# Two transformer layers with routed experts, attention and feed-forward blocks

A Trainium2 kernel in Tile, and a series of changes to it. Each change is traced through the code, then its result is given.

The kernel keeps 1,024 tokens of width 512 in `x_sb` as eight tiles of 128 and adds each block's result back into it. Many matrix products run as three float32r matmuls over operands that `split` cuts into a high and a low part. `ffn0` routes tokens to at most 47 slots of 128 rows and pipelines 8 shared-expert jobs and 47 slot jobs: `gather` fetches rows on GpSimd three jobs ahead, `load_gu` and `load_d` refill two-entry weight rings from the sync queue, and `add_slot` accumulates results into `y_rows` in DRAM. `attention0` breaks its work into small units for PSUM tiles and interleaves those of different token tiles. The framework derives every semaphore from the recorded reads and writes, and a tile's slot is released after its last access.

## The inputs

The reference program's inputs, by name, type and shape:

~~~text
L0_attn_hidden_states: float32 [1, 1024, 512]
L0_attn_w_qkv: float32 [768, 512]
L0_attn_b_qkv: float32 [768]
L0_attn_w_dense: float32 [512, 512]
L0_attn_b_dense: float32 [512]
L0_ffn_gate_w: float32 [16, 512]
L0_ffn_bias: float32 [16]
L0_ffn_Wg: float32 [16, 256, 512]
L0_ffn_Wu: float32 [16, 256, 512]
L0_ffn_Wd: float32 [16, 512, 256]
L0_ffn_Sg: float32 [256, 512]
L0_ffn_Su: float32 [256, 512]
L0_ffn_Sd: float32 [512, 256]
L1_attn_Wqkv: float32 [512, 384]
L1_attn_bqkv: float32 [384]
L1_attn_Wo: float32 [128, 512]
L1_attn_bo: float32 [512]
L1_ffn_up: float32 [16, 32, 128]
L1_ffn_down: float32 [16, 128, 32]
L1_ffn_perm: int32 [512]
~~~

## The kernel

This version passes the check below. Parts that the changes do not touch are left out, as marked.

~~~python
from contextlib import ExitStack, contextmanager, nullcontext
import concourse.bass as bass
import concourse.tile as tile
from concourse import mybir
from concourse.masks import make_identity
from concourse._compat import with_exitstack
F32 = mybir.dt.float32
F32R = mybir.dt.float32r
BF16 = mybir.dt.bfloat16
F16 = mybir.dt.float16
I32 = mybir.dt.int32
AF = mybir.ActivationFunctionType
ALU = mybir.AluOpType
AX = mybir.AxisListType
PSUM = bass.MemoryType.PSUM
DRAM = bass.MemoryType.DRAM
P = 128
NT = 8
S = NT * P
H = 512
KC = H // P
E = 16
I = 256
TOPK = 4
EPS = 1e-5
NEG = -3.0e38
SLOTS = 47
SW = 48
XW = H + E
# ... lines 30 to 53 left out
):
    nc = tc.nc
    const = ctx.enter_context(tc.tile_pool(name="const", bufs=1))
    small = ctx.enter_context(tc.tile_pool(name="small", bufs=4))
    xnp = ctx.enter_context(tc.tile_pool(name="xn", bufs=2))
    dram = ctx.enter_context(tc.tile_pool(name="dram", bufs=1, space=DRAM))
    psum = {}
    @contextmanager
    def psum_pools(**bufs):
        with ExitStack() as st:
            for tag, (banks, n) in bufs.items():
                pool = st.enter_context(tc.tile_pool(name="ps" + tag, bufs=n, space=PSUM))
                psum[tag] = (pool, banks)
            yield
    def ptile(tag):
        pool, banks = psum[tag]
        shape = [P, 512] if banks == 1 else [P, banks, 512]
        return pool.tile(shape, F32, tag="ps", name="p" + tag)
    def tile_a():
        return ptile("A")
    def tile_b():
        return ptile("B")
    def tile_c():
        return ptile("C")
    def split(hi, lo, src):
        nc.scalar.copy(hi, src)
        nc.vector.tensor_tensor(lo, src, hi.bitcast(F32), ALU.subtract)
    def product(out, terms):
        n = len(terms)
        for i, (ah, al, bh, bl) in enumerate(terms):
            nc.tensor.matmul(out, lhsT=ah, rhs=bh, start=(i == 0), stop=False)
            nc.tensor.matmul(out, lhsT=ah, rhs=bl, start=False, stop=False)
            nc.tensor.matmul(out, lhsT=al, rhs=bh, start=False, stop=(i == n - 1))
    x_sb = const.tile([P, NT, H], F32, name="x_sb")
# ... lines 88 to 91 left out
    ident = const.tile([P, P], F32, name="ident")
    make_identity(nc, ident)
    mhalf = const.tile([P, 1], F32, name="mhalf")
    nc.gpsimd.memset(mhalf, -0.5)
    def constant(shape, dtype, name):
        return const.tile(shape, dtype, name=name)
# ... lines 98 to 114 left out
    x_rows = dram.tile([S + P, XW], F32, name="x_rows")
    y_rows = dram.tile([S + P, H], F32, name="y_rows")
    def fill_constants():
        with tc.tile_pool(name="fill", bufs=1) as pool:
            wg_sb = pool.tile([P, KC, E], F32, name="wg_sb")
# ... lines 120 to 132 left out
            def count(tf, n, base=0, channel=0, step=1):
                ti = pool.tile([P, n], I32, name="count")
                nc.gpsimd.iota(ti, pattern=[[step, n]], base=base, channel_multiplier=channel)
                nc.gpsimd.tensor_copy(tf, ti)
# ... lines 137 to 151 left out
    early = early_stack.enter_context(tc.tile_pool(name="early", bufs=1))
    wqkv_h = early.tile([P, KC, 768], F32R, name="wqkv_h")
    wqkv_l = early.tile([P, KC, 768], F32R, name="wqkv_l")
    bqkv_sb = early.tile([P, 768], F32, name="bqkv_sb")
    wd_h = early.tile([P, KC, H], F32R, name="wd_h")
    wd_l = early.tile([P, KC, H], F32R, name="wd_l")
    bd_sb = early.tile([P, H], F32, name="bd_sb")
    cos_sb = early.tile([P, NT, 16], F32, name="cos_sb")
    sin_sb = early.tile([P, NT, 16], F32, name="sin_sb")
    def load_early(pool):
        for c in range(KC):
            for src, hi, lo in ((w_qkv, wqkv_h, wqkv_l), (w_dense, wd_h, wd_l)):
                n = src.shape[-1]
                raw = pool.tile([P, 768], F32, tag="raw", name="raw")
                nc.sync.dma_start(out=raw[:, :n], in_=src[:, c, :])
                split(hi[:, c, :], lo[:, c, :], raw[:, :n])
        nc.sync.dma_start(out=bqkv_sb, in_=b_qkv.partition_broadcast(P))
        nc.sync.dma_start(out=cos_sb, in_=cos_t)
        nc.sync.dma_start(out=sin_sb, in_=sin_t)
        nc.sync.dma_start(out=bd_sb, in_=b_dense.partition_broadcast(P))
    late = {}
    def load_late(pool):
        def new(name, shape, dtype=F32):
            late[name] = pool.tile(shape, dtype, name=name)
            return late[name]
        up_sb = new("up", [P, 4, 4, P])
        nc.gpsimd.memset(up_sb, 0.0)
        for j in range(4):
            rows = bass.ts(j, 32)
            nc.sync.dma_start(out=up_sb[rows, j], in_=up[rows])
        nc.sync.dma_start(out=new("down", [P, 16, 32]), in_=down)
        nc.sync.dma_start(out=new("w1", [P, KC, 384]), in_=w_qkv1)
        nc.sync.dma_start(out=new("bqk1", [P, 2]), in_=b_qk1)
        nc.sync.dma_start(out=new("bv1", [P, P]), in_=b_v1.partition_broadcast(P))
        nc.sync.dma_start(out=new("wo1", [P, H]), in_=w_o1)
        nc.sync.dma_start(out=new("bo1", [P, H]), in_=b_o1.partition_broadcast(P))
        pm = new("pm", [P, KC, H], F32R)
        pmt = new("pmt", [P, KC, H], F32R)
        with tc.tile_pool(name="perm", bufs=1) as pp:
            prow_i = pp.tile([P, H], I32, name="prow_i")
            pcol_i = pp.tile([P, KC], I32, name="pcol_i")
            nc.sync.dma_start(out=prow_i, in_=perm_row.partition_broadcast(P))
            nc.sync.dma_start(out=pcol_i, in_=perm_col)
            irow_i = pp.tile([P, H], I32, name="irow_i")
            icol_i = pp.tile([P, KC], I32, name="icol_i")
            nc.gpsimd.iota(irow_i, pattern=[[1, H]], base=0, channel_multiplier=0)
            nc.gpsimd.iota(icol_i, pattern=[[P, KC]], base=0, channel_multiplier=1)
            prow = pp.tile([P, H], F32, name="prow")
            pcol = pp.tile([P, KC], F32, name="pcol")
            irow = pp.tile([P, H], F32, name="irow")
            icol = pp.tile([P, KC], F32, name="icol")
            for dst, src in ((prow, prow_i), (pcol, pcol_i), (irow, irow_i), (icol, icol_i)):
                nc.vector.tensor_copy(dst, src)
            for c in range(KC):
                nc.vector.tensor_scalar(
                    pm[:, c, :], prow, icol[:, c : c + 1], None, ALU.is_equal
                )
                nc.vector.tensor_scalar(
                    pmt[:, c, :], irow, pcol[:, c : c + 1], None, ALU.is_equal
                )
    def layernorm(t):
        st = small.tile([P, 6], F32, tag="st", name="st")
        mv = small.tile([P, 2], F32, tag="mv", name="mv")
        rstd = small.tile([P, 1], F32, tag="rstd", name="rstd")
        nc.vector.bn_stats(st, x_sb[:, t, :])
        nc.vector.bn_aggr(mv, st)
        nc.vector.tensor_scalar_add(rstd, mv[:, 1:2], EPS)
        nc.gpsimd.tensor_tensor(rstd, rstd, mhalf, ALU.pow)
        xn = xnp.tile([P, H], F32, tag="xn", name="xn")
        nc.vector.tensor_scalar(
            xn, x_sb[:, t, :], mv[:, 0:1], rstd, ALU.subtract, ALU.mult
        )
        return xn
    def transpose_split(xn, hi, lo):
        ps = tile_c()
        for c in range(KC):
            nc.tensor.transpose(ps[:, bass.ts(c, P)], xn[:, bass.ts(c, P)], ident)
        split(hi, lo, ps.rearrange("p (c q) -> p c q", c=KC))
    def layernorm_all(pool, rows=None):
        xh = pool.tile([P, KC, S], F32R, name="xh")
        xl = pool.tile([P, KC, S], F32R, name="xl")
        for t in range(NT):
            tok = bass.ts(t, P)
            xn = layernorm(t)
            if rows is not None:
                nc.sync.dma_start(out=rows[tok, 0:H], in_=xn)
            transpose_split(xn, xh[:, :, tok], xl[:, :, tok])
        return xh, xl
    def ffn0(first_work, load_more):
        with ExitStack() as st:
            fp = st.enter_context(tc.tile_pool(name="f0", bufs=2))
            gp = st.enter_context(tc.tile_pool(name="f0g", bufs=1))
            st.enter_context(psum_pools(G=(1, 2), C=(1, 2), R=(1, 2), Y=(1, 2)))
            raw_gu = [gp.tile([P, 2048], F32, name=f"raw_gu{i}") for i in range(2)]
            raw_d = [gp.tile([P, 1024], F32, name=f"raw_d{i}") for i in range(2)]
            def split_gu(raw):
                wh = fp.tile([P, KC, 512], F32R, tag="wh", name="wh")
                wl = fp.tile([P, KC, 512], F32R, tag="wl", name="wl")
                for c in range(KC):
                    split(wh[:, c, :], wl[:, c, :], raw[:, bass.ts(c, 512)])
                return wh, wl
            xh, xl = layernorm_all(gp, x_rows)
            nc.sync.dma_start(out=raw_gu[1], in_=w_exp[E, :, 0:2048])
            nc.sync.dma_start(out=raw_d[1], in_=w_exp[E, :, 2048:3072])
            first_work()
            nc.sync.dma_start(
                out=y_rows.rearrange("(t p) h -> p t h", p=P),
                in_=zero[:, 0:H].unsqueeze(1).to_broadcast([P, NT + 1, H]),
# ... lines 260 to 262 left out
            rp = rs.enter_context(tc.tile_pool(name="f0r", bufs=1))
            scT = rp.tile([E, S], F32, name="scT")
# ... lines 265 to 278 left out
            sc = rp.tile(full, F32, name="sc")
# ... lines 280 to 283 left out
            def running(v, name):
                w = rp.tile(list(v.shape), F32, name=name)
                last_two = v.shape[1] * v.shape[2] if len(v.shape) == 3 else v.shape[1]
                flat = [x.rearrange("p t e -> p (t e)") if len(v.shape) == 3 else x for x in (v, w)]
                nc.vector.tensor_tensor_scan(
                    flat[1], starts.rearrange("p t e -> p (t e)")[:, 0:last_two], flat[0],
                    0.0, ALU.mult, ALU.add,
                )
                return w
            top = rp.tile([P, NT, 8], F32, name="top")
# ... lines 294 to 296 left out
            above = rp.tile(full, F32, name="above")
            equal = rp.tile(full, F32, name="equal")
            nc.vector.tensor_tensor(above, sc, fourth, ALU.is_gt)
            nc.vector.tensor_tensor(equal, sc, fourth, ALU.is_equal)
            room = rp.tile([P, NT], F32, name="room")
            nc.vector.tensor_reduce(room, above, AX.X, ALU.add)
            nc.vector.tensor_scalar(room, room, -1.0, float(TOPK), ALU.mult, ALU.add)
            nth = running(equal, "nth")
            nc.vector.tensor_tensor(nth, nth, room.unsqueeze(2).to_broadcast(full), ALU.is_le)
            nc.vector.tensor_mul(equal, equal, nth)
            nc.vector.tensor_add(above, above, equal)
            chosen = rp.tile([P, NT + 1, E], BF16, name="chosen")
# ... lines 309 to 311 left out
            nc.tensor.matmul(
                pc[:, 0 : (NT + 1) * E], lhsT=before,
                rhs=chosen.rearrange("p t e -> p (t e)"), start=True, stop=False,
            )
            for t in range(NT):
                nc.tensor.matmul(
                    pc[:, (t + 1) * E : (NT + 1) * E], lhsT=ones,
                    rhs=chosen[:, t : t + 1, :].to_broadcast([P, NT - t, E]),
                    start=False, stop=(t == NT - 1),
                )
            which = running(above, "which")
            nc.vector.tensor_mul(which, which, above)
            pick = rp.tile([P, NT, TOPK, E], F32, name="pick")
# ... lines 325 to 328 left out
            cw = rp.tile(full, F32, name="cw")
            den = rp.tile([P, NT], F32, name="den")
            nc.vector.tensor_mul(cw, above, sc)
            nc.vector.tensor_reduce(den, cw, AX.X, ALU.add)
            nc.vector.tensor_scalar_add(den, den, 1e-20)
            nc.vector.reciprocal(den, den)
            nc.vector.scalar_tensor_tensor(
                cw, cw, 0.5, den.unsqueeze(2).to_broadcast(full), ALU.mult, ALU.mult
            )
            nc.sync.dma_start(
                out=x_rows[0:S, H:XW].rearrange("(t p) e -> p t e", p=P), in_=cw
            )
            cnt_i = rp.tile([P, E], I32, name="cnt_i")
            n_slots = rp.tile([P, E], F32, name="n_slots")
# ... lines 343 to 346 left out
            first = rp.tile([P, E], F32, name="first")
            nc.vector.tensor_sub(first, upto, n_slots)
            expert_i = gp.tile([1, SW], I32, name="expert_i")
            fresh = gp.tile([1, SW], I32, name="fresh")
            last_i = gp.tile([1, 1], I32, name="last_i")
            is_expert = gp.tile([P, SW, E], F32, name="is_expert")
            slot_expert = rp.tile([P, SW], F32, name="slot_expert")
            def experts_of_slots():
                last = rp.tile([P, 1], F32, name="last")
                slot = rp.tile([P, SW], F32, name="slot")
                past = rp.tile([P, SW, E], F32, name="past")
                nc.vector.tensor_scalar_add(last, upto[:, E - 1 : E], -1.0)
                nc.vector.tensor_scalar(slot, slot_row, last, None, ALU.min)
                nc.vector.tensor_tensor(
                    past, upto.unsqueeze(1).to_broadcast([P, SW, E]),
                    slot.unsqueeze(2).to_broadcast([P, SW, E]), ALU.is_le,
                )
                nc.vector.tensor_reduce(slot_expert, past, AX.X, ALU.add)
                nc.vector.tensor_copy(expert_i, slot_expert[0:1])
                nc.vector.tensor_copy(last_i, last[0:1])
                nc.vector.memset(fresh, 1)
                nc.vector.tensor_tensor(
# ... lines 369 to 371 left out
            pos = rp.tile(full, F32, name="pos")
            nc.vector.scalar_tensor_tensor(
                pos, first.unsqueeze(1).to_broadcast(full), float(P),
                pc[:, 0 : NT * E].rearrange("p (t e) -> p t e", e=E), ALU.mult, ALU.add,
            )
            nc.vector.tensor_mul(pick, pick, pos.unsqueeze(2).to_broadcast([P, NT, TOPK, E]))
            row = rp.tile([P, NT, TOPK], F32, name="row")
            nc.vector.tensor_reduce(row, pick, AX.X, ALU.add)
            row_i = rp.tile([P, NT, TOPK], I32, name="row_i")
            part_i = rp.tile([P, NT, TOPK], I32, name="part_i")
            lo = rp.tile([P, NT, TOPK], F16, name="lo")
            hi = rp.tile([P, NT, TOPK], F16, name="hi")
            val = rp.tile([P, NT, TOPK], F16, name="val")
# ... lines 385 to 393 left out
            for t in range(NT):
                at = rp.tile([P, TOPK, P], F16, tag="at", name="at", bufs=2)
                of = rp.tile([P, TOPK, SW], F16, tag="of", name="of", bufs=2)
# ... lines 397 to 405 left out
                for k in range(TOPK):
                    nc.tensor.matmul(
                        pt[:, 0:SW], lhsT=at[:, k], rhs=of[:, k],
                        start=(t == 0 and k == 0), stop=(t == NT - 1 and k == TOPK - 1),
                    )
                if t == 1:
                    experts_of_slots()
            token = gp.tile([P, SW], I32, name="token")
            nc.vector.tensor_scalar(token, pt[:, 0:SW], pad_col, None, ALU.add)
            nc.vector.tensor_tensor(
                is_expert, slot_expert.unsqueeze(2).to_broadcast([P, SW, E]),
                expert_row.unsqueeze(1).to_broadcast([P, SW, E]), ALU.is_equal,
            )
            rs.close()
            sp = st.enter_context(tc.tile_pool(name="f0s", bufs=2))
            issued = {}
            def load(s, ring, lo, n, regs):
                issued[s] = nc.sync.dma_start(
                    out=ring[s % 2],
                    in_=w_exp[bass.ds(regs[0], 1), :, bass.ds(lo, n)].rearrange("o p f -> (o p) f"),
                    cond=(regs[1] > 0),
                )
            def load_gu(s):
                with tc.issue_after(issued[s - 2].ins) if s >= 2 else nullcontext():
                    e = nc.sync.value_load(expert_i[0:1, s : s + 1], min_val=0, max_val=E - 1)
                    f = nc.sync.value_load(fresh[0:1, s : s + 1], min_val=0, max_val=1)
                load(s, raw_gu, 0, 2048, (e, f))
                return e, f
            def load_d(s, e, f):
                load(s, raw_d, 2048, 1024, (e, f))
            def gather(s):
                g = sp.tile([P, XW], F32, tag="g", name="g", bufs=4)
                nc.gpsimd.indirect_dma_start(
                    g, None, x_rows[:, :],
                    bass.IndirectOffsetOnAxis(ap=token[:, s : s + 1], axis=0),
                )
                return g
            def transposed(g, s):
                ps = ptile("C")
                for c in range(KC):
                    nc.tensor.transpose(ps[:, bass.ts(c, P)], g[:, bass.ts(c, P)], ident)
                gh = sp.tile([P, KC, P], F32R, tag="gh", name="gh")
                gl = sp.tile([P, KC, P], F32R, tag="gl", name="gl")
                split(gh, gl, ps.rearrange("p (c q) -> p c q", c=KC))
                junk = sp.tile([P, E], F32, tag="junk", name="junk")
                w = sp.tile([P, 1], F32, tag="w", name="w", bufs=4)
                nc.vector.scalar_tensor_tensor(
                    junk, g[:, H:XW], 1.0, is_expert[:, s, :], ALU.mult, ALU.mult, accum_out=w
                )
                return gh, gl, w
            def gate_up(lh, ll, wts):
                pg = ptile("G")
                product(pg, [(lh[:, c, :], ll[:, c, :], wts[0][:, c, :], wts[1][:, c, :]) for c in range(KC)])
                sg = fp.tile([P, I], F32, tag="sg", name="sg")
                nc.scalar.activation(sg, pg[:, 0:I], AF.Silu)
                z = fp.tile([P, I], F32, tag="z", name="z")
                nc.vector.tensor_mul(z, sg, pg[:, I : 2 * I])
                return z
            def project(z, wd):
                pz = ptile("R")
                for ic in range(2):
                    nc.tensor.transpose(pz[:, bass.ts(ic, P)], z[:, bass.ts(ic, P)], ident)
                zT = fp.tile([P, I], F32, tag="zT", name="zT")
                nc.scalar.copy(zT, pz[:, 0:I])
                def finish():
                    py = ptile("Y")
                    for ic in range(2):
                        nc.tensor.matmul(
                            py, lhsT=zT[:, bass.ts(ic, P)], rhs=wd[:, bass.ts(ic, 512)],
                            start=(ic == 0), stop=(ic == 1),
                        )
                    return py
                return finish
            def add_shared(py, t):
                y = sp.tile([P, H], F32, tag="y", name="y", bufs=3)
                nc.scalar.mul(y, py, 0.5)
                nc.gpsimd.tensor_add(x_sb[:, t, :], x_sb[:, t, :], y)
            def add_slot(py, s, w):
                y = sp.tile([P, H], F32, tag="y", name="y", bufs=3)
                nc.scalar.activation(y, py, AF.Copy, scale=w)
                nc.gpsimd.indirect_dma_start(
                    y_rows[:, :], bass.IndirectOffsetOnAxis(ap=token[:, s : s + 1], axis=0),
                    y, None, compute_op=ALU.add,
                )
            jobs = [("t", t) for t in range(NT)] + [("s", s) for s in range(SLOTS)]
            n_jobs = len(jobs)
            gs, xs, zs, fin, regs = {}, {}, {}, {}, {}
            def rows_of(j):
                if j < n_jobs and jobs[j][0] == "s":
                    gs[j] = gather(jobs[j][1])
            def prepare(j):
                if j >= n_jobs:
                    return
                kind, i = jobs[j]
                if kind == "t":
                    xs[j] = (xh[:, :, bass.ts(i, P)], xl[:, :, bass.ts(i, P)], None, w_shared)
                else:
                    xs[j] = (*transposed(gs.pop(j), i), split_gu(raw_gu[i % 2]))
                    if i + 2 < SLOTS:
                        regs[i + 2] = load_gu(i + 2)
            for s in range(2):
                regs[s] = load_gu(s)
            load_d(0, *regs[0])
            rows_of(NT)
            rows_of(NT + 1)
            prepare(0)
            for j in range(n_jobs + 2):
                rows_of(j + 3)
                if j < n_jobs:
                    lh, ll, w, wts = xs[j]
                    zs[j] = gate_up(lh, ll, wts)
                prepare(j + 1)
                if 1 <= j <= n_jobs:
                    kind, i = jobs[j - 1]
                    fin[j - 1] = project(zs.pop(j - 1), raw_d[1] if kind == "t" else raw_d[i % 2])
                if j >= 2:
                    kind, i = jobs[j - 2]
                    py = fin.pop(j - 2)()
                    if kind == "t":
                        add_shared(py, i)
                        if i == NT - 1:
                            load_d(1, *regs[1])
                    else:
                        add_slot(py, i, xs[j - 2][2])
                        if i + 2 < SLOTS:
                            load_d(i + 2, *regs[i + 2])
                if j == NT + 2:
                    load_more(fp)
            for t in range(NT):
                g = sp.tile([P, H], F32, tag="y", name="back", bufs=3)
                nc.sync.dma_start(out=g, in_=y_rows[bass.ts(t, P), :])
                nc.vector.tensor_add(x_sb[:, t, :], x_sb[:, t, :], g)
    def attention0():
        with tc.tile_pool(name="a0", bufs=1) as ap1, tc.tile_pool(
            name="a0w", bufs=2
        ) as ap2, tc.tile_pool(name="a0p", bufs=8) as ap3, psum_pools(
            M=(1, 7), B=(1, 1)
        ):
            psum["C"] = psum["M"]
            psum["A"] = psum["M"]
            kz = ap1.tile([P, 2, 4, S], F32R, name="kz")
            nc.gpsimd.memset(kz.bitcast(F32), 0.0)
            va = ap1.tile([P, NT, 8, 32], F32, name="va")
            nc.gpsimd.memset(va, 1.0)
            qr = ap1.tile([P, NT, 32, 16], F32, name="qr")
            augs = [ap1.tile([P, 32, 64], F32R, name=f"aug{i}") for i in range(2)]
            kaug = ap1.tile([P, 8, 64], F32R, name="kaug")
            for aug in (*augs, kaug):
                nc.gpsimd.memset(aug[:, :, 48:64].bitcast(F32), 0.0)
            nc.gpsimd.memset(kaug[:, :, 48:50].bitcast(F32), 1.0)
            def prepare(t):
                state = {}
                tok = bass.ts(t, P)
                def norm():
                    state["xn"] = layernorm(t)
                    nc.gpsimd.tensor_add(x_sb[:, t, :], x_sb[:, t, :], bd_sb)
                def turn():
                    xh = ap2.tile([P, KC, P], F32R, tag="xh", name="xh", bufs=1)
                    xl = ap2.tile([P, KC, P], F32R, tag="xl", name="xl", bufs=1)
                    state["x"] = xh, xl
                    transpose_split(state["xn"], xh, xl)
                def qkv(dst, lo, n):
                    cols = bass.ds(lo, n)
                    xh, xl = state["x"]
                    product(dst[:, :n], [
                        (xh[:, c, :], xl[:, c, :], wqkv_h[:, c, cols], wqkv_l[:, c, cols])
                        for c in range(KC)
                    ])
                def rotated(v, n):
                    rot = ap2.tile([P, 32, 16], F32, tag="rot", name="rot", bufs=1)[:, 0:n]
                    half = [P, n, 8]
                    cos = cos_sb[:, t, :].unsqueeze(1).to_broadcast([P, n, 16])
                    sin_a = sin_sb[:, t, 0:8].unsqueeze(1).to_broadcast(half)
                    sin_b = sin_sb[:, t, 8:16].unsqueeze(1).to_broadcast(half)
                    nc.vector.tensor_mul(rot[:, :, 0:8], v[:, :, 8:16], sin_a)
                    nc.vector.tensor_mul(rot[:, :, 8:16], v[:, :, 0:8], sin_b)
                    nc.vector.tensor_mul(v, v, cos)
                    nc.vector.tensor_add(v, v, rot)
                def project_kv():
                    k = ap2.tile([P, 8, 16], F32, tag="k", name="k")
# ... lines 586 to 599 left out
                def project_q():
                    pq = tile_c()
                    qkv(pq, 0, 512)
                    q = qr[:, t]
                    nc.vector.tensor_add(q.rearrange("p g d -> p (g d)"), pq, bqkv_sb[:, 0:512])
                def rotate_q():
                    rotated(qr[:, t], 32)
                def keys():
                    pt = turned([kaug[:, 2 * i : 2 * i + 2, :] for i in range(4)])
                    for j in range(2):
                        rows = bass.ts(j, 64)
                        nc.scalar.copy(
                            kz[rows, j, :, tok],
                            pt[rows, :].rearrange("p (i q) -> p i q", i=4),
                        )
# ... lines 615 to 618 left out
            def turned(blocks):
                pt = tile_c().bitcast(F32R)
                for i, b in enumerate(blocks):
                    nc.tensor.transpose(pt[:, bass.ts(i, P)], b.rearrange("p j d -> p (j d)"), ident_r)
                return pt
            def queries(aug, qt, i):
                pt = turned([aug[:, 8 * i + 2 * r : 8 * i + 2 * r + 2, :] for r in range(4)])
                nc.scalar.copy(qt[:, i, :], pt)
            def maxima(t):
                state = {}
                aug = aug_of[t]
                n_keys = (t + 1) * P
                n_ch = 1 if n_keys <= 512 else 2
                nm = ap2.tile([P, 2, 32], F32, tag="nm", name="nm")
                def parts():
                    nc.gpsimd.memset(aug[:, :, 48:50].bitcast(F32), 0.0)
                    q = qr[:, t]
                    nc.scalar.copy(aug[:, :, 0:16], q)
                    hi = aug[:, :, 0:16].bitcast(F32)
                    nc.scalar.copy(aug[:, :, 16:32], hi)
                    nc.vector.tensor_sub(aug[:, :, 32:48], q, hi)
                def begin(i):
                    if i == 0:
                        state["qt"] = ap2.tile([P, 4, 512], F32R, tag="qt1", name="qt1", bufs=1)
                    queries(aug, state["qt"], i)
                def unit(i, r, j, ch):
                    n = min(512, n_keys - ch * 512)
                    diag = ch == n_ch - 1
                    pa = ptile("M")
                    nc.tensor.matmul(
                        pa[:, :n],
                        lhsT=state["qt"][:, i, bass.ts(r, P)],
                        rhs=kz[:, j, i, bass.ds(ch * 512, n)],
                        start=True,
                        stop=not diag,
                    )
                    if diag:
                        nc.tensor.matmul(
                            pa[:, n - P : n], lhsT=ident_b, rhs=cmask, start=False, stop=True
                        )
                    h = 8 * i + 2 * r + j
                    nc.vector.tensor_reduce(
                        nm[:, ch, h : h + 1], pa[:, :n], AX.X, ALU.max, negate=True
                    )
                def last():
                    if n_ch == 2:
                        nc.vector.tensor_tensor(nm[:, 0, :], nm[:, 0, :], nm[:, 1, :], ALU.min)
                    m = nm[:, 0, :].unsqueeze(2)
                    nc.vector.tensor_copy(aug[:, 0:32, 48:49], m)
                    nc.vector.tensor_sub(
                        aug[:, 0:32, 49:50], m, aug[:, 0:32, 48:49].bitcast(F32)
                    )
                units = []
                for i in range(4):
                    units.append((0.5, lambda i=i: begin(i)))
                    for r in range(4):
                        for j in range(2):
                            for ch in range(n_ch):
                                n = min(512, n_keys - ch * 512)
                                units.append((
                                    0.07 + n / 960.0, lambda i=i, r=r, j=j, ch=ch: unit(i, r, j, ch)
                                ))
                for i in range(3):
                    at = 1 + (i + 1) * (1 + 8 * n_ch) - 1
                    units.insert(at - 4, units.pop(at))
                return [(1.0, parts), *units, (0.3, last)]
            def attend(t):
                state = {}
                aug = aug_of[t]
                cn = ap2.tile([P, 2, 4, 4, 16], F32, tag="cn", name="cn")
                def begin(i):
                    if i == 0:
                        state["qt"] = ap2.tile([P, 4, 512], F32R, tag="qt2", name="qt2")
                    queries(aug, state["qt"], i)
                def scores(s, kt, j4):
                    i, j = 2 * s + j4 // 2, j4 % 2
                    pa = tile_a()
                    nc.tensor.matmul(
                        pa, lhsT=kz[:, j, i, bass.ts(kt, P)], rhs=state["qt"][:, i, :],
                        start=True, stop=True,
                    )
                    pt = ap3.tile([P, 512], F32, tag="pt", name="pt")
                    nc.scalar.activation(pt, pa, AF.Exp, scale=1.0 / 16.0)
                    if kt == t:
                        v = pt.rearrange("p (r q) -> p r q", q=P)
                        nc.gpsimd.affine_select(
                            out=v, in_=v, pattern=[[0, 4], [1, P]], compare_op=ALU.is_ge,
                            fill=0.0, base=0, channel_multiplier=-1,
                        )
                    state[s, kt, j4] = pt
                def values(s, kt):
                    if kt == 0:
                        state[s] = tile_b()
                    for j in range(4):
                        nc.tensor.matmul(
                            state[s][bass.ts(j, 32), :],
                            lhsT=va[:, kt, 4 * s + j, :],
                            rhs=state.pop((s, kt, j)),
                            start=(kt == 0),
                            stop=(kt == t),
                        )
                def leave(s):
                    state["ct", s] = ap2.tile([P, 512], F32, tag="ct", name="ct", bufs=2)
                    nc.scalar.copy(state["ct", s], state[s])
                def turn(s):
# ... lines 724 to 728 left out
                    rs = small.tile([P, 16], F32, tag="rs", name="rs")
# ... lines 730 to 735 left out
                def turn_all():
                    flat = cn.rearrange("p s r j d -> p (s r j d)")
                    ch = ap2.tile([P, KC, P], F32R, tag="ch", name="ch", bufs=1)
                    cl = ap2.tile([P, KC, P], F32R, tag="cl", name="cl", bufs=1)
                    state["c"] = ch, cl
                    transpose_split(flat, ch, cl)
                def dense():
                    ch, cl = state["c"]
                    po = tile_c()
                    product(po, [
                        (ch[:, c, :], cl[:, c, :], wd_h[:, c, :], wd_l[:, c, :]) for c in range(KC)
                    ])
                    nc.vector.tensor_add(x_sb[:, t, :], x_sb[:, t, :], po)
                steps = [(s, kt) for s in range(2) for kt in range(t + 1)]
                units = [(0.5, lambda: begin(0)), (0.5, lambda: begin(1))]
                for n, (s, kt) in enumerate(steps):
                    before_ = steps[n - 1] if n else None
                    for j in range(4):
                        units.append((0.5, lambda s=s, kt=kt, j=j: scores(s, kt, j)))
                        if j == 1 and before_:
                            units.append((0.9, lambda b=before_: values(*b)))
                            if before_ == (0, t):
                                units.append((0.1, lambda: leave(0)))
                    if n == 0:
                        units += [(0.5, lambda: begin(2)), (0.5, lambda: begin(3))]
                    if n == t + 2 or (t == 0 and n == 1):
                        units.append((0.7, lambda: turn(0)))
                tail = [
# ... lines 764 to 767 left out
            def spread(a, b):
                both = []
                for w in (a, b):
                    total, done = sum(c for c, _ in w), 0.0
                    for c, u in w:
                        both.append(((done + c / 2) / total, len(both), c, u))
                        done += c
                return [(c, u) for _, _, c, u in sorted(both, key=lambda x: x[:2])]
            def run(units):
                for _, u in units:
                    u()
            order = [1, 3, 5, 7, 6, 4, 2, 0]
            aug_of = {t: augs[i % 2] for i, t in enumerate(order)}
            run([*prepare(0), *prepare(1)])
            run(spread(maxima(order[0]), [*prepare(2), *prepare(3)]))
            ready = 4
            tail = []
            for i, t in enumerate(order):
                body, nxt = attend(t)
                for at, u in zip((2, 3, 7, 12, 17), tail):
                    body.insert(at, u)
                side = maxima(order[i + 1]) if i + 1 < NT else []
                more = []
                if i + 2 < NT:
                    while ready <= order[i + 2]:
                        more += prepare(ready)
                        ready += 1
                if more:
# ... lines 796 to 800 left out
    def ffn1(final):
        ov = out.rearrange("(t p) h -> p t h", p=P)
        with tc.tile_pool(name="f1", bufs=2) as fp, tc.tile_pool(name="f1g", bufs=4) as gp, tc.tile_pool(name="f1x", bufs=1) as gx, psum_pools(A=(2, 2), B=(1, 2), C=(1, 2)):
            xh, xl = layernorm_all(gx)
            def permuted(n):
                xp = fp.tile([P, 4, 512], F32, tag="xp", name="xp")
# ... lines 807 to 819 left out
            def up_gelu(xp, i):
                gs = []
                for pair in range(2):
# ... lines 823 to 828 left out
                    g = gp.tile([P, 2, 512], F32, tag="g", name="g")
                    nc.scalar.activation(g, pa, AF.Gelu)
                    gs.append(g)
                return gs
            def down_t(gs, i, yT):
                pb = tile_b()
                for j in range(4):
                    nc.tensor.matmul(
                        pb[bass.ts(j, 32), :],
                        lhsT=late["down"][:, i * 4 + j, :],
                        rhs=gs[j // 2][:, j % 2, :],
                        start=True,
                        stop=True,
                    )
                split(yT[0][:, i, :], yT[1][:, i, :], pb)
# ... lines 844 to 858 left out
            xps = [permuted(0), permuted(1)]
            waiting = None
            for n in range(2):
                yT = [
                    fp.tile([P, 4, 512], F32R, tag=f"yT{part}", name=f"yT{part}")
                    for part in range(2)
                ]
                for i in range(4):
                    gs = up_gelu(xps[n], i)
                    if waiting is not None:
                        down_t(*waiting)
                        if i == 0:
                            unpermuted(waiting[2], n - 1)
                    waiting = (gs, i, yT)
            down_t(*waiting)
            unpermuted(waiting[2], 1)
    def attention1():
        scale = 1.0 / float(P) ** 0.5
        with tc.tile_pool(name="a1", bufs=1) as ap1, tc.tile_pool(name="a1w", bufs=2) as ap2, psum_pools(A=(2, 2), B=(1, 2), C=(1, 2)):
            qkT = ap1.tile([P, 2, S], F32, name="qkT")
            v = ap1.tile([P, NT, P], F32, name="v")
            w1_h = ap1.tile([P, KC, 384], F32R, name="w1_h")
            w1_l = ap1.tile([P, KC, 384], F32R, name="w1_l")
            split(w1_h, w1_l, late["w1"])
            rs = ap1.tile([P, NT], F32, name="rs")
# ... lines 884 to 910 left out
            def probabilities(t):
# ... lines 912 to 917 left out
                nm = small.tile([P, 1], F32, tag="nm1", name="nm1")
                nc.vector.tensor_reduce(nm, pa, AX.XY, ALU.max, negate=True)
                nc.vector.tensor_scalar_mul(nm, nm, scale)
                pr = ap2.tile([P, 2, 512], F32, tag="pr", name="pr")
                sm = small.tile([P, 1], F32, tag="sm1", name="sm1")
# ... lines 923 to 925 left out
            def transposed(pr, pT, tt):
                for n in range(2):
                    ps = tile_c()
                    for k in range(4):
                        nc.tensor.transpose(ps[:, bass.ts(k, P)], pr[:, n, bass.ts(k, P)], ident)
                    nc.any.tensor_copy(
                        pT[:, n * 4 : n * 4 + 4, bass.ts(tt, P)],
                        ps.rearrange("p (k q) -> p k q", k=4),
                    )
            def project(pT, n):
                pb = tile_b()
                for kt in range(NT):
                    nc.tensor.matmul(
                        pb, lhsT=v[:, kt, :], rhs=pT[:, kt, :],
                        start=(kt == 0), stop=(kt == NT - 1),
                    )
                oT = ap2.tile([P, 512], F32, tag="oT", name="oT")
                nc.scalar.copy(oT, pb)
                for tt in range(4):
                    t = n * 4 + tt
                    po = tile_b()
                    nc.tensor.matmul(po, lhsT=oT[:, bass.ts(tt, P)], rhs=late["wo1"], start=True, stop=True)
                    nc.vector.scalar_tensor_tensor(
                        x_sb[:, t, :], po, rs[:, t : t + 1], x_sb[:, t, :], ALU.mult, ALU.add
                    )
            pr = probabilities(0)
            for n in range(2):
                pT = ap2.tile([P, NT, 512], F32, tag="pT", name="pT")
# ... lines 954 to 962 left out
    late_pool = ctx.enter_context(tc.tile_pool(name="late", bufs=1))
# ... lines 964 to 967 left out
def kernel(**inputs):
# ... lines 969 to 972 left out
    def chunks(w):
        return w.reshape(-1, P, w.shape[-1]).transpose(1, 0, 2)
    def rows_last(w):
        wt = np.swapaxes(w, -1, -2)
        wt = wt.reshape(*wt.shape[:-2], -1, P, wt.shape[-1])
        wt = np.swapaxes(wt, -2, -3)
        return wt.reshape(*wt.shape[:-2], -1)
    def expert(gate, up, down):
        gu = [rows_last(a["L0_ffn_" + n]) for n in (gate, up)]
        gu = np.stack([w.reshape(*w.shape[:-1], KC, I) for w in gu], axis=-2)
        return np.concatenate([gu.reshape(*gu.shape[:-3], -1), rows_last(a["L0_ffn_" + down])], axis=-1)
    w_exp = np.concatenate([expert("Wg", "Wu", "Wd"), expert("Sg", "Su", "Sd")[None]])
    def by_head(w):
        w = w.reshape(4, 2, 6, 16, -1)
        q = w[:, :, 0:4].transpose(0, 2, 1, 3, 4).reshape(512, -1)
        return np.concatenate([q, w[:, :, 4].reshape(128, -1), w[:, :, 5].reshape(128, -1)])
# ... lines 989 to 1017 left out
    args = [
        nc.dram_tensor(k, v.shape, mybir.dt.from_np(v.dtype), kind="ExternalInput").ap()
        for k, v in arrays.items()
    ]
    args.append(nc.dram_tensor("out_0_dram", (S, H), F32, kind="ExternalOutput").ap())
# ... lines 1023 to 1027 left out
~~~

## The check

Each version is built for the chip and then run in the instruction-level simulator with its race detector on. The run must end, and the outputs must be finite and agree with the reference within bounds. A version can fail by a data race (a PSUM bank conflict among them), a semaphore race, a deadlock, NaN or inf, wrong values, a read of memory that it has not written, or a refusal by the build. The simulator fills memory that was never written with NaN and refuses most reads of bytes that still belong to an earlier tile. Tile gives a tile its slot at its first write; tiles of one tag take their slots in the order in which the code first writes them, while other ready work may be reordered; a deadlock over slots is found when the kernel is built.

## Change 1, to the kernel above

~~~diff
--- before.py
+++ after.py
@@ -420,13 +420,15 @@
             sp = st.enter_context(tc.tile_pool(name="f0s", bufs=2))
             issued = {}
             def load(s, ring, lo, n, regs):
-                issued[s] = nc.sync.dma_start(
+                ins = nc.sync.dma_start(
                     out=ring[s % 2],
                     in_=w_exp[bass.ds(regs[0], 1), :, bass.ds(lo, n)].rearrange("o p f -> (o p) f"),
                     cond=(regs[1] > 0),
                 )
+                issued[s] = nc.cur_bb, ins.ins
             def load_gu(s):
-                with tc.issue_after(issued[s - 2].ins) if s >= 2 else nullcontext():
+                block, ins = issued.get(s - 2, (None, None))
+                with tc.issue_after(ins) if block is nc.cur_bb else nullcontext():
                     e = nc.sync.value_load(expert_i[0:1, s : s + 1], min_val=0, max_val=E - 1)
                     f = nc.sync.value_load(fresh[0:1, s : s + 1], min_val=0, max_val=1)
                 load(s, raw_gu, 0, 2048, (e, f))
@@ -509,28 +511,45 @@
             rows_of(NT)
             rows_of(NT + 1)
             prepare(0)
-            for j in range(n_jobs + 2):
-                rows_of(j + 3)
-                if j < n_jobs:
+            def middle(j):
+                kind, i = jobs[j]
+                fin[j] = project(zs.pop(j), raw_d[1] if kind == "t" else raw_d[i % 2])
+            def end(j):
+                kind, i = jobs[j]
+                py = fin.pop(j)()
+                if kind == "t":
+                    add_shared(py, i)
+                    if i == NT - 1:
+                        load_d(1, *regs[1])
+                else:
+                    add_slot(py, i, xs[j][2])
+                    if i + 2 < SLOTS:
+                        load_d(i + 2, *regs[i + 2])
+            def work(jobs_now):
+                for j in jobs_now:
+                    rows_of(j + 3)
                     lh, ll, w, wts = xs[j]
                     zs[j] = gate_up(lh, ll, wts)
-                prepare(j + 1)
-                if 1 <= j <= n_jobs:
-                    kind, i = jobs[j - 1]
-                    fin[j - 1] = project(zs.pop(j - 1), raw_d[1] if kind == "t" else raw_d[i % 2])
-                if j >= 2:
-                    kind, i = jobs[j - 2]
-                    py = fin.pop(j - 2)()
-                    if kind == "t":
-                        add_shared(py, i)
-                        if i == NT - 1:
-                            load_d(1, *regs[1])
-                    else:
-                        add_slot(py, i, xs[j - 2][2])
-                        if i + 2 < SLOTS:
-                            load_d(i + 2, *regs[i + 2])
-                if j == NT + 2:
-                    load_more(fp)
+                    prepare(j + 1)
+                    if j - 1 in zs:
+                        middle(j - 1)
+                    if j - 2 in fin:
+                        end(j - 2)
+                    if j == NT + 2:
+                        load_more(fp)
+                middle(j)
+                if j - 1 in fin:
+                    end(j - 1)
+                end(j)
+            bounds = [NT + s for s in (0, *range(32, SLOTS, 3), SLOTS)]
+            work(range(0, bounds[1]))
+            last_slot = nc.values_load(last_i[0:1, 0:1], min_val=0, max_val=SLOTS - 1)
+            def work_from(k):
+                if k + 1 < len(bounds):
+                    with tc.If(last_slot >= bounds[k] - NT):
+                        work(range(bounds[k], bounds[k + 1]))
+                        work_from(k + 1)
+            work_from(1)
             for t in range(NT):
                 g = sp.tile([P, H], F32, tag="y", name="back", bufs=3)
                 nc.sync.dma_start(out=g, in_=y_rows[bass.ts(t, P), :])
~~~

The change stops the slot pipeline at slot 32, drains it there, and runs the remaining slots in groups of three inside nested `tc.If` blocks that compare `last_slot` with each group's first slot. Two things are to be checked: whether `g` tiles gathered in one block are right and free their slots when read only in the nested block, and whether `regs` values stay valid across blocks.

`gather` draws `g` from four buffers; iteration j gathers job j + 3, and `prepare(j + 1)` reads job j + 1. `work(range(0, bounds[1]))` ends at j = 39, with slots 33 and 34 gathered but unread. The first `tc.If` reads both, but a conditional block is scheduled as one unit, so a tile of the enclosing block is released only after the whole block, nested blocks included. Inside it jobs 40 to 42 gather slots 35, 36 and 37; `prepare(43)` reads 35 there, and its buffer goes to 37.

At the second `tc.If` the four buffers hold slots 33, 34, 36 and 37. Its first statement, `rows_of(46)`, needs a fifth. Slots 36 and 37 are released after this block, 33 and 34 after the first block, which contains it. The block waits for its own end.

`wh`, `wl`, `gh` and `gl`, two buffers each, are also held, by jobs 40 and 43, but the code asks for them later, in `prepare(44)`. `regs` are in order: `prepare(43)` sets `regs[37]` in the block enclosing `end(43)`.

Verdict: it deadlocks.

Result: the version deadlocked.

~~~text
DeadlockException: Deadlock detected!
Tile g_3576 (needed by I-3575, BassTileConditionalBlock from kernel.py::549) is waiting for a slot of tag 'g' (without tag= or offset=, a tile's tag is its name) of pool 'f0s' (bufs=4); all of that tag's slots are held by g_3157, g_3233, g_3409, g_3476.
If the tiles on a line above must be live at the same time, raise bufs= for their tag or give some of them another tag.
  line 1042, in kernel: with tile.TileContext(nc) as tc:
~~~

## Change 2, to the kernel above

~~~diff
--- before.py
+++ after.py
@@ -420,21 +420,23 @@
             sp = st.enter_context(tc.tile_pool(name="f0s", bufs=2))
             issued = {}
             def load(s, ring, lo, n, regs):
-                issued[s] = nc.sync.dma_start(
+                ins = nc.sync.dma_start(
                     out=ring[s % 2],
                     in_=w_exp[bass.ds(regs[0], 1), :, bass.ds(lo, n)].rearrange("o p f -> (o p) f"),
                     cond=(regs[1] > 0),
                 )
+                issued[s] = nc.cur_bb, ins.ins
             def load_gu(s):
-                with tc.issue_after(issued[s - 2].ins) if s >= 2 else nullcontext():
+                block, ins = issued.get(s - 2, (None, None))
+                with tc.issue_after(ins) if block is nc.cur_bb else nullcontext():
                     e = nc.sync.value_load(expert_i[0:1, s : s + 1], min_val=0, max_val=E - 1)
                     f = nc.sync.value_load(fresh[0:1, s : s + 1], min_val=0, max_val=1)
                 load(s, raw_gu, 0, 2048, (e, f))
                 return e, f
             def load_d(s, e, f):
                 load(s, raw_d, 2048, 1024, (e, f))
-            def gather(s):
-                g = sp.tile([P, XW], F32, tag="g", name="g", bufs=4)
+            def gather(s, tag="g", bufs=4):
+                g = sp.tile([P, XW], F32, tag=tag, name="g", bufs=bufs)
                 nc.gpsimd.indirect_dma_start(
                     g, None, x_rows[:, :],
                     bass.IndirectOffsetOnAxis(ap=token[:, s : s + 1], axis=0),
@@ -506,31 +508,53 @@
             for s in range(2):
                 regs[s] = load_gu(s)
             load_d(0, *regs[0])
-            rows_of(NT)
-            rows_of(NT + 1)
             prepare(0)
-            for j in range(n_jobs + 2):
-                rows_of(j + 3)
-                if j < n_jobs:
+            def middle(j):
+                kind, i = jobs[j]
+                fin[j] = project(zs.pop(j), raw_d[1] if kind == "t" else raw_d[i % 2])
+            def end(j):
+                kind, i = jobs[j]
+                py = fin.pop(j)()
+                if kind == "t":
+                    add_shared(py, i)
+                    if i == NT - 1:
+                        load_d(1, *regs[1])
+                else:
+                    add_slot(py, i, xs[j][2])
+                    if i + 2 < SLOTS:
+                        load_d(i + 2, *regs[i + 2])
+            def work(jobs_now, ahead):
+                for j in jobs_now:
+                    if ahead and j + 3 in jobs_now:
+                        rows_of(j + 3)
+                    if j not in xs:
+                        prepare(j)
                     lh, ll, w, wts = xs[j]
                     zs[j] = gate_up(lh, ll, wts)
-                prepare(j + 1)
-                if 1 <= j <= n_jobs:
-                    kind, i = jobs[j - 1]
-                    fin[j - 1] = project(zs.pop(j - 1), raw_d[1] if kind == "t" else raw_d[i % 2])
-                if j >= 2:
-                    kind, i = jobs[j - 2]
-                    py = fin.pop(j - 2)()
-                    if kind == "t":
-                        add_shared(py, i)
-                        if i == NT - 1:
-                            load_d(1, *regs[1])
-                    else:
-                        add_slot(py, i, xs[j - 2][2])
-                        if i + 2 < SLOTS:
-                            load_d(i + 2, *regs[i + 2])
-                if j == NT + 2:
-                    load_more(fp)
+                    if j + 1 in jobs_now:
+                        prepare(j + 1)
+                    if j - 1 in zs:
+                        middle(j - 1)
+                    if j - 2 in fin:
+                        end(j - 2)
+                    if j == NT + 2:
+                        load_more(fp)
+                middle(j)
+                if j - 1 in fin:
+                    end(j - 1)
+                end(j)
+            groups = [range(NT + s, NT + min(s + 3, SLOTS)) for s in range(32, SLOTS, 3)]
+            def rows_of_group(k):
+                if k < len(groups):
+                    for j in groups[k]:
+                        gs[j] = gather(j - NT)
+            work(range(0, NT + 32), True)
+            last_slot = nc.values_load(last_i[0:1, 0:1], min_val=0, max_val=SLOTS - 1)
+            rows_of_group(0)
+            for k, jobs_now in enumerate(groups):
+                rows_of_group(k + 1)
+                with tc.If(last_slot >= jobs_now[0] - NT):
+                    work(jobs_now, False)
             for t in range(NT):
                 g = sp.tile([P, H], F32, tag="y", name="back", bufs=3)
                 nc.sync.dma_start(out=g, in_=y_rows[bass.ts(t, P), :])
~~~

The change runs slots from 32 on in groups of three, each in its own sequential `tc.If` on `last_slot`, and gathers a group's rows outside these blocks, one group ahead. Two things are to be checked: whether every gather ahead of an `If` gets a `g` slot without waiting on reads inside that block, and whether `raw_gu` and `raw_d` hold each group's weights across blocks.

`work(range(0, NT + 32), True)` gathers only jobs of its own range and reads them all, so the four `g` buffers come free. `rows_of_group(0)` takes three, for slots 32 to 34, and slot 35 of `rows_of_group(1)` takes the fourth. Slots 36 and 37 wait until 32 and 33 are released after the first `tc.If`. That block reads slots 32 to 34 only and, with `ahead` False, gathers nothing, so it is ready without 36 and 37. Every later block's three gathers precede the next group's in the tag's order, and 3 fit in 4. Gathers wait for earlier blocks, but no block waits for a later group's gathers.

`prepare` splits `raw_gu[i % 2]` before `load_gu(i + 2)` refills it, and `end` runs the matmuls on `raw_d[i % 2]` before `load_d(i + 2)`. Slots 33 and 34 thus load the weights of 35 and 36 inside the first block, which drains all three jobs before it closes. The thresholds 32, 35, 38, 41 and 44 rise against one `last_slot`, so a block that runs follows blocks that ran and loaded its weights.

Verdict: it passes the check.

Result: the version passed the check.

## Change 3, on top of change 2

~~~diff
--- before.py
+++ after.py
@@ -435,8 +435,8 @@
                 return e, f
             def load_d(s, e, f):
                 load(s, raw_d, 2048, 1024, (e, f))
-            def gather(s, tag="g", bufs=4):
-                g = sp.tile([P, XW], F32, tag=tag, name="g", bufs=bufs)
+            def gather(s):
+                g = sp.tile([P, XW], F32, tag="g", name="g", bufs=4)
                 nc.gpsimd.indirect_dma_start(
                     g, None, x_rows[:, :],
                     bass.IndirectOffsetOnAxis(ap=token[:, s : s + 1], axis=0),
@@ -523,16 +523,12 @@
                     add_slot(py, i, xs[j][2])
                     if i + 2 < SLOTS:
                         load_d(i + 2, *regs[i + 2])
-            def work(jobs_now, ahead):
+            def work(jobs_now):
                 for j in jobs_now:
-                    if ahead and j + 3 in jobs_now:
-                        rows_of(j + 3)
-                    if j not in xs:
-                        prepare(j)
+                    rows_of(j + 3)
                     lh, ll, w, wts = xs[j]
                     zs[j] = gate_up(lh, ll, wts)
-                    if j + 1 in jobs_now:
-                        prepare(j + 1)
+                    prepare(j + 1)
                     if j - 1 in zs:
                         middle(j - 1)
                     if j - 2 in fin:
@@ -543,18 +539,15 @@
                 if j - 1 in fin:
                     end(j - 1)
                 end(j)
-            groups = [range(NT + s, NT + min(s + 3, SLOTS)) for s in range(32, SLOTS, 3)]
-            def rows_of_group(k):
-                if k < len(groups):
-                    for j in groups[k]:
-                        gs[j] = gather(j - NT)
-            work(range(0, NT + 32), True)
+            bounds = [NT + s for s in (0, *range(32, SLOTS, 3), SLOTS)]
+            work(range(0, bounds[1]))
             last_slot = nc.values_load(last_i[0:1, 0:1], min_val=0, max_val=SLOTS - 1)
-            rows_of_group(0)
-            for k, jobs_now in enumerate(groups):
-                rows_of_group(k + 1)
-                with tc.If(last_slot >= jobs_now[0] - NT):
-                    work(jobs_now, False)
+            def work_from(k):
+                if k + 1 < len(bounds):
+                    with tc.If(last_slot >= bounds[k] - NT):
+                        work(range(bounds[k], bounds[k + 1]))
+                        work_from(k + 1)
+            work_from(1)
             for t in range(NT):
                 g = sp.tile([P, H], F32, tag="y", name="back", bufs=3)
                 nc.sync.dma_start(out=g, in_=y_rows[bass.ts(t, P), :])
~~~

The change replaces the sequential `tc.If` groups with nested ones and lets `rows_of(j + 3)` and `prepare(j + 1)` run past the end of a group. Two things are to be checked: whether `gs` and `xs` hold each job's entry, from job `NT` on, before it is used, and whether `g` and `wh` tiles written in one block keep their slots until the nested block reads them.

Iteration j sets `gs[j + 3]`, and `prepare(j + 1)` pops `gs[j + 1]` and sets `xs[j + 1]`. Job 8 is gathered at j = 5, popped at j = 7 and used at j = 8. The dictionaries are filled as the code is traced, through ranges 0–39, 40–42, 43–45 and on without a gap, so every entry exists before its use.

Those entries are tiles that now cross blocks. Jobs 41 and 42 are gathered at j = 38 and 39, outside every `tc.If`, and read inside the first. A block is one scheduling unit, so their two `g` buffers return only when the first block, with all nested in it, has ended. That block itself gathers jobs 43, 44 and 45, reads only 43 of them, and leaves 44 and 45 for the second block.

Four of four buffers are then held by jobs 41, 42, 44 and 45. The second block opens with `rows_of(46)` and needs one more, yet two return after it and two after its parent. Nothing can move. `wh`, held twice by jobs 40 and 43, would stop `prepare(44)` too, but `rows_of` stands first.

Verdict: it deadlocks.

Result: the version deadlocked.

~~~text
DeadlockException: Deadlock detected!
Tile g_3568 (needed by I-3567, BassTileConditionalBlock from kernel.py::547) is waiting for a slot of tag 'g' (without tag= or offset=, a tile's tag is its name) of pool 'f0s' (bufs=4); all of that tag's slots are held by g_3149, g_3225, g_3401, g_3468.
If the tiles on a line above must be live at the same time, raise bufs= for their tag or give some of them another tag.
  line 1040, in kernel: with tile.TileContext(nc) as tc:
~~~

## Change 4, on top of change 2

This one passes the check and is taken as given; later changes start from it.

~~~diff
--- before.py
+++ after.py
@@ -435,8 +435,8 @@
                 return e, f
             def load_d(s, e, f):
                 load(s, raw_d, 2048, 1024, (e, f))
-            def gather(s, tag="g", bufs=4):
-                g = sp.tile([P, XW], F32, tag=tag, name="g", bufs=bufs)
+            def gather(s):
+                g = sp.tile([P, XW], F32, tag="g", name="g", bufs=4)
                 nc.gpsimd.indirect_dma_start(
                     g, None, x_rows[:, :],
                     bass.IndirectOffsetOnAxis(ap=token[:, s : s + 1], axis=0),
~~~

## Change 5, on top of change 4

~~~diff
--- before.py
+++ after.py
@@ -436,7 +436,7 @@
             def load_d(s, e, f):
                 load(s, raw_d, 2048, 1024, (e, f))
             def gather(s):
-                g = sp.tile([P, XW], F32, tag="g", name="g", bufs=4)
+                g = sp.tile([P, XW], F32, tag=f"g{s % 6}", name="g", bufs=1)
                 nc.gpsimd.indirect_dma_start(
                     g, None, x_rows[:, :],
                     bass.IndirectOffsetOnAxis(ap=token[:, s : s + 1], axis=0),
@@ -508,6 +508,8 @@
             for s in range(2):
                 regs[s] = load_gu(s)
             load_d(0, *regs[0])
+            rows_of(NT)
+            rows_of(NT + 1)
             prepare(0)
             def middle(j):
                 kind, i = jobs[j]
~~~

The change gives `gather` six tags, `g0` to `g5` by `s % 6`, with one buffer each, and restores the early `rows_of(NT)` and `rows_of(NT + 1)` calls. Two things are to be checked: whether each gather ahead of a `tc.If` finds its tag's buffer free of tiles read only in that block, and whether repeated gathers of slots 0 and 1 leave `gs` and their buffers right.

Slots 32, 33 and 34 take tags `g2`, `g3` and `g4`; slots 35, 36 and 37 take `g5`, `g0` and `g1`; slot 38 returns to `g2`. Neighbouring groups of three therefore share no tag. `rows_of_group(k + 1)`, ahead of block k, needs only the buffers of group k − 1, whose readers sit in block k − 1, already closed. For groups 0 and 1 the previous holders are slots 26 to 31, read inside `work(range(0, NT + 32), True)`. In that run slot s is gathered at j = s + 5, and slot s − 6, the tag's previous holder, is read by `prepare` at j = s + 1. Each buffer is free in time.

`rows_of(NT)` and `rows_of(NT + 1)` put slots 0 and 1 in `g0` and `g1`. At j = 5 and 6 the loop gathers them again, and `gs[8]` and `gs[9]` now name the second tiles. The first tiles have one access each, their own DMA write, so their release waits for no reader and the second gather gets the buffer. `prepare(8)` at j = 7 reads the second tile, filled from the same `token` column.

Verdict: it passes the check.

Result: the version passed the check.
